# A change to a kernel

A Trainium2 kernel in Tile for eight cores. Each change is traced through the code before it is run; then its result is given, and at the end why.

## The inputs

From the reference program:

~~~python
kernel_name = 'mk_decoder_preln_d1_seqx_r4_195fe3'
~~~

The reference program's inputs, by name, type and shape, before any split over the cores:

~~~text
x: bfloat16 [16, 128, 1024]
ctx_4096: bfloat16 [16, 128, 1024]
L0_attn_Wq: bfloat16 [1024, 1024]
L0_attn_Wk: bfloat16 [1024, 256]
L0_attn_Wv: bfloat16 [1024, 256]
L0_attn_Wo: bfloat16 [1024, 1024]
L0_ffn_W_res: bfloat16 [16, 1024]
L0_ffn_W_pre: bfloat16 [4, 1024]
L0_ffn_W_post: bfloat16 [4, 1024]
L0_ffn_H_res_base: bfloat16 [4, 4]
L0_ffn_H_pre_base: bfloat16 [4]
L0_ffn_H_post_base: bfloat16 [4]
L0_ffn_gate: bfloat16 [1]
L0_ffn_W_branch: bfloat16 [256, 256]
~~~

## The kernel

This version passes the check below.

~~~python
import numpy as np
import ml_dtypes
from concourse import mybir
F32 = mybir.dt.float32
BF = mybir.dt.bfloat16
ALU = mybir.AluOpType
AF = mybir.ActivationFunctionType
X = mybir.AxisListType.X
NEG = -1.0e9
CORES = [list(range(8))]
def input_shard_spec():
    s = (("core_a", "core_b", "hbm"), None, None)
    return {"x": s, "ctx_4096": s}
def _consts():
    n = 128
    t = np.arange(n)
    I = np.eye(n)
    def fwd(freqs, even):
        m = np.zeros((n, n))
        ang = 2 * np.pi * np.outer(t, freqs) / n
        m[:, :64] = np.cos(ang)
        m[:, 64:] = -np.sin(ang)
        if even:
            m[:, 64] = (-1.0) ** t
        return m
    fe = np.arange(64)
    fo = np.arange(64) + 0.5
    Fe, Fo = fwd(fe, True), fwd(fo, False)
    sw = np.concatenate([np.arange(64, 128), np.arange(64)])
    def inv(freqs, even, conj_first, scale):
        g1 = np.zeros((n, n))
        g2 = np.zeros((n, n))
        ang = 2 * np.pi * np.outer(freqs, t) / n
        c, s = np.cos(ang) * 2 / n, np.sin(ang) * 2 / n
        g1[:64], g1[64:] = c, c
        sgn = 1.0 if conj_first else -1.0
        g2[:64], g2[64:] = sgn * s, -sgn * s
        if even:
            g1[0] = 1.0 / n
            g1[64] = (-1.0) ** t / n
            g2[0] = 0
            g2[64] = 0
        return g1 * scale, g2 * scale
    G1, G2 = inv(fe, True, True, 1.0)
    Ge1, Ge2 = inv(fe, True, False, 0.5)
    Go1, Go2 = inv(fo, False, False, 0.5)
    D = I.copy()
    D[127, :] -= 1.0
    sel = np.zeros((n, n))
    sel[127, :] = 1.0
    R = np.zeros((n, n))
    for b in range(4):
        for d in range(16):
            R[b * 32 + d + 16, b * 32 + d] = -1.0
            R[b * 32 + d, b * 32 + d + 16] = 1.0
    invf = 1.0 / (500000.0 ** (np.arange(0, 32, 2) / 32.0))
    ang = np.outer(np.tile(invf, 8), t)
    cos, sin = np.cos(ang), np.sin(ang)
    mN = np.where(t[None, :] > t[:, None], NEG, 0.0)
    mT = mN.T
    first = dict(ident=I, R=R, cos=cos, sin=sin, D=D, Fe=Fe, Fesw=Fe[:, sw], Fo=Fo, Fosw=Fo[:, sw])
    second = dict(mN=mN, mT=mT, G1=G1, G2=G2, Ge1=Ge1, Ge2=Ge2, Go1=Go1, Go2=Go2, sel=sel)
    return first, second
def kernel(tc, ins, outs):
    nc = tc.nc
    V, S, T, G = nc.vector, nc.scalar, nc.tensor, nc.gpsimd
    out = outs[0]
    first, second = _consts()
    pools = []
    def bfarr(d):
        return np.concatenate([d[k] for k in d], axis=1).astype(ml_dtypes.bfloat16)
    import contextlib
    with contextlib.ExitStack() as es:
        cp = es.enter_context(tc.sbuf_pool(name="cp", bufs=1))
        wk = es.enter_context(tc.sbuf_pool(name="wk", bufs=2))
        big = es.enter_context(tc.sbuf_pool(name="big", bufs=1))
        wqp = es.enter_context(tc.sbuf_pool(name="wqp", bufs=2))
        psA = es.enter_context(tc.psum_pool(name="psA", bufs=2))
        psB = es.enter_context(tc.psum_pool(name="psB", bufs=4))
        def pb(dt=F32):
            w = 512 if dt == F32 else 1024
            return psB.tile([128, w], dt, name="pb")
        S.preload_act_table_set("natural_log_exp_and_others")
        x = cp.tile([128, 2, 1024], BF, name="x")
        for b in range(2):
            nc.sync.dma_start(x[:, b], ins["x"][b])
        cst1 = cp.tile([128, 128 * len(first)], BF, name="cst1")
        c1 = nc.inline_tensor(bfarr(first), name="cst_first")
        G.dma_start(cst1[:], c1[:, :])
        cst2 = cp.tile([128, 128 * len(second)], BF, name="cst2")
        c2 = nc.inline_tensor(bfarr(second), name="cst_second")
        C = {}
        for i, k in enumerate(first):
            C[k] = cst1[:, i * 128 : (i + 1) * 128]
        for i, k in enumerate(second):
            C[k] = cst2[:, i * 128 : (i + 1) * 128]
        ident = C["ident"]
        ctx = cp.tile([128, 2, 1024], BF, name="ctx")
        for b in range(2):
            G.dma_start(ctx[:, b], ins["ctx_4096"][b])
        G.dma_start(cst2[:], c2[:, :])
        wkk = cp.tile([128, 8, 256], BF, name="wkk")
        nc.sync.dma_start(wkk[:], ins["L0_attn_Wk"][:, :].rearrange("(a p) n -> p a n", p=128))
        wqv = ins["L0_attn_Wq"][:, :].rearrange("(a p) n -> p a n", p=128)
        wq2 = big.tile([128, 8, 2, 4, 128], BF, name="wq2", offset=16384)
        for a in range(4):
            wq = wqp.tile([128, 2, 1024], BF, name="wq")
            nc.sync.dma_start(wq[:], wqv[:, 2 * a : 2 * a + 2])
            for i in range(2):
                for h in range(2):
                    V.tensor_copy(wq2[:, 2 * a + i, h].rearrange("p j (r d) -> p j r d", r=4), wq[:, i, 512 * h : 512 * h + 512].rearrange("p (r j d) -> p j r d", r=4, j=4))
        wv = cp.tile([128, 8, 256], BF, name="wv")
        nc.sync.dma_start(wv[:], ins["L0_attn_Wv"][:, :].rearrange("(a p) n -> p a n", p=128))
        wo = big.tile([128, 8, 1024], BF, name="wo", offset=0)
        wov = ins["L0_attn_Wo"][:, :].rearrange("(h r j d) n -> r d h j n", h=2, r=4, j=4, d=32)
        for r in range(4):
            for h in range(2):
                nc.sync.dma_start(wo[32 * r : 32 * r + 32, 4 * h : 4 * h + 4], wov[r][:, h])
        wb = cp.tile([128, 2, 256], BF, name="wb")
        nc.sync.dma_start(wb[:], ins["L0_ffn_W_branch"][:, :].rearrange("(a p) n -> p a n", p=128))
        wc = cp.tile([24, 1024], BF, name="wc")
        nc.sync.dma_start(wc[0:16], ins["L0_ffn_W_res"][:, :])
        nc.sync.dma_start(wc[16:20], ins["L0_ffn_W_pre"][:, :])
        nc.sync.dma_start(wc[20:24], ins["L0_ffn_W_post"][:, :])
        base = cp.tile([128, 25], BF, name="base")
        nc.sync.dma_start(base[:, 0:16], ins["L0_ffn_H_res_base"][:, :].flatten().partition_broadcast(128))
        nc.sync.dma_start(base[:, 16:20], ins["L0_ffn_H_pre_base"][:].partition_broadcast(128))
        nc.sync.dma_start(base[:, 20:24], ins["L0_ffn_H_post_base"][:].partition_broadcast(128))
        nc.sync.dma_start(base[:, 24:25], ins["L0_ffn_gate"][:].partition_broadcast(128))
        kz = cp.tile([128, 2, 4, 256], BF, name="kz")
        G.memset(kz[:], 0.0)
        vz = cp.tile([128, 2, 2, 4, 160], BF, name="vz")
        G.memset(vz[:], 0.0)
        oz = cp.tile([128, 4, 160], BF, name="oz")
        G.memset(oz[:], 0.0)
        G.memset(oz[:, :, 0:32], 1.0)
        ozf = oz[:].rearrange("p r c -> p (r c)")
        eps = cp.tile([128, 2], F32, name="eps")
        G.memset(eps[:, 0:1], 1e-5)
        G.memset(eps[:, 1:2], 1.1920929e-07)
        def mm(o, l, r, start, stop, **kw):
            T.matmul(o, l, r, start=start, stop=stop, skip_group_check=True, **kw)
        def ln_stats(src, tag):
            st = wk.tile([128, 2, 6], F32, name="st")
            for h in range(2):
                V.bn_stats(st[:, h], src[:, 512 * h : 512 * h + 512])
            mv = wk.tile([128, 2], F32, name="mv")
            V.bn_aggr(mv[:], st[:])
            lv = wk.tile([128, 1], F32, name="lv")
            S.activation(lv[:], mv[:, 1:2], AF.Ln, bias=eps[:, 0:1])
            rs = wk.tile([128, 1], F32, name="rs" + tag)
            S.activation(rs[:], lv[:], AF.Exp, scale=-0.5)
            nmr = wk.tile([128, 1], F32, name="nmr" + tag)
            V.scalar_tensor_tensor(nmr[:], mv[:, 0:1], -1.0, rs[:], ALU.mult, ALU.mult)
            return mv, rs, nmr
        xT = cp.tile([128, 8, 2, 128], BF, name="xT")
        for b in range(2):
            mv, rs, nmr = ln_stats(x[:, b], "1")
            xh = wk.tile([128, 1024], BF, name="xh", tag="s1")
            V.tensor_scalar(xh[:], x[:, b], rs[:], nmr[:], ALU.mult, ALU.add)
            pt = pb(BF)
            for k in range(8):
                T.transpose(pt[:, 128 * k : 128 * k + 128], xh[:, 128 * k : 128 * k + 128], ident)
            S.copy(xT[:, :, b], pt[:].rearrange("p (k t) -> p k t", k=8))
        Vs = {}
        for nm in ("Fe", "Fesw", "Fo", "Fosw"):
            Vs[nm] = cp.tile([128, 2, 1024], BF, name="V" + nm)
        for b in range(2):
            vp = wk.tile([128, 1024], BF, name="vp", tag="s2")
            for h in range(2):
                sl = slice(512 * h, 512 * h + 512)
                p = pb()
                mm(p[:], C["D"], ctx[:, b, sl], True, True)
                V.tensor_copy(vp[:, sl], p[:])
            for i, nm in enumerate(Vs):
                for h in range(2):
                    sl = slice(512 * h, 512 * h + 512)
                    p = pb()
                    mm(p[:], C[nm], vp[:, sl], True, True)
                    if i % 2:
                        S.copy(Vs[nm][:, b, sl], p[:])
                    else:
                        V.tensor_copy(Vs[nm][:, b, sl], p[:])
        cosb = C["cos"].unsqueeze(1).to_broadcast([128, 4, 128])
        sinb = C["sin"].unsqueeze(1).to_broadcast([128, 4, 128])
        qT = cp.tile([128, 8, 256], BF, name="qT")
        def rope(pq, dst):
            qr = wk.tile([128, 512], BF, name="qr")
            S.copy(qr[:], pq[:])
            q3 = qr[:].rearrange("p (m t) -> p m t", t=128)
            qc = wk.tile([128, 512], BF, name="qc")
            qs = wk.tile([128, 512], BF, name="qs")
            V.tensor_tensor(qc[:].rearrange("p (m t) -> p m t", t=128), q3, cosb, op=ALU.mult)
            V.tensor_tensor(qs[:].rearrange("p (m t) -> p m t", t=128), q3, sinb, op=ALU.mult)
            pr = pb()
            mm(pr[:], ident, qc[:], True, False)
            mm(pr[:], C["R"], qs[:], False, True)
            dst(pr)
        pk = pb()
        for hf in range(2):
            for a in range(8):
                mm(pk[:, 256 * hf : 256 * hf + 256], wkk[:, a, 128 * hf : 128 * hf + 128], xT[:, a].rearrange("p b t -> p (b t)"), a == 0, a == 7)
        def dk(pr):
            for r in range(4):
                o = kz[32 * r : 32 * r + 32, :, r]
                i = pr[32 * r : 32 * r + 32].rearrange("p (h t) -> p h t", h=2)
                if r % 2:
                    S.copy(o, i)
                else:
                    V.tensor_copy(o, i)
        rope(pk, dk)
        for m2 in range(4):
            pq = pb()
            for mi in range(2):
                m = 2 * m2 + mi
                for a in range(8):
                    mm(pq[:, 256 * mi : 256 * mi + 256], wq2[:, a, m // 4, m % 4], xT[:, a].rearrange("p b t -> p (b t)"), a == 0, a == 7)
            def dq(pr, m2=m2):
                S.copy(qT[:, 2 * m2 : 2 * m2 + 2], pr[:].rearrange("p (m t) -> p m t", m=2))
            rope(pq, dq)
        for b in range(2):
            pv = pb()
            for a in range(8):
                mm(pv[:, 0:256], xT[:, a, b], wv[:, a], a == 0, a == 7)
            S.copy(vz[:, b, :, :, 0:32], pv[:, 0:256].rearrange("p (h r d) -> p h r d", h=2, r=4))
        wcT = cp.tile([128, 8, 24], BF, name="wcT")
        pw = pb(BF)
        for k in range(8):
            T.transpose(pw[:, 24 * k : 24 * k + 24], wc[0:24, 128 * k : 128 * k + 128], ident[0:24, 0:24])
        V.tensor_copy(wcT[:], pw[:, 0:192].rearrange("p (k n) -> p k n", k=8))
        g1 = cp.tile([128, 4], F32, name="g1")
        V.tensor_scalar(g1[:, 0:1], base[:, 24:25], -80.0, None, ALU.max)
        S.activation(g1[:, 1:2], g1[:, 0:1], AF.Exp, scale=-1.0)
        V.tensor_scalar(g1[:, 2:3], g1[:, 1:2], 1.0, None, ALU.add)
        V.reciprocal(g1[:, 3:4], g1[:, 2:3])
        gi = cp.tile([128, 16], F32, name="gi")
        G.memset(gi[:], 0.0)
        omg = cp.tile([128, 1], F32, name="omg")
        V.tensor_scalar(omg[:], g1[:, 3:4], -1.0, 1.0, ALU.mult, ALU.add)
        for i in range(4):
            V.tensor_copy(gi[:, 5 * i : 5 * i + 1], omg[:])
        SC = 1.0 / np.sqrt(32.0)
        x1s, Hs, outb = {}, {}, {}
        def attention(b):
            bs = slice(128 * b, 128 * b + 128)
            negm = wk.tile([128, 2, 4, 4], BF, name="negm")
            PT = wk.tile([128, 8, 512], BF, name="PT")
            ctxT = wk.tile([128, 8, 128], BF, name="ctxT")
            mN = C["mN"].unsqueeze(1).to_broadcast([128, 4, 128])
            mT = C["mT"].unsqueeze(1).to_broadcast([128, 4, 128])
            for hf in range(2):
                for j in range(4):
                    p = pb()
                    mm(p[:].rearrange("p (r k) -> p r k", r=4), ident, mN, True, False)
                    mm(p[:].rearrange("p (r k) -> p r k", r=4), qT[:, 4 * hf + j, bs], kz[:, hf, :, bs], False, True)
                    V.tensor_reduce(negm[:, hf, j], p[:].rearrange("p (r k) -> p r k", r=4), axis=X, op=ALU.max, negate=True)
            for hf in range(2):
                for r in range(4):
                    g = 4 * hf + r
                    p = pb()
                    p3 = p[:].rearrange("p (j q) -> p j q", j=4)
                    mm(p3, ident, mT, True, False)
                    mm(p3, kz[:, hf, r, bs], qT[:, 4 * hf : 4 * hf + 4, bs], False, False)
                    for j in range(4):
                        mm(p[:, 128 * j : 128 * j + 128], negm[:, hf, j, r : r + 1].to_broadcast([128, 128]), ident, False, j == 3)
                    S.activation(PT[:, g], p[:], AF.Exp, scale=SC)
                pc = pb()
                ps = pb()
                vzf = vz[:, b, hf].rearrange("p r c -> p (r c)")
                for r in range(4):
                    mm(pc[:], vzf[:, 128 * r : 128 * r + 128], PT[:, 4 * hf + r], r == 0, r == 3)
                    mm(ps[:], ozf[:, 128 * r : 128 * r + 128], PT[:, 4 * hf + r], r == 0, r == 3)
                lns = wk.tile([128, 512], F32, name="lns")
                S.activation(lns[:], ps[:], AF.Ln)
                rin = wk.tile([128, 512], F32, name="rin")
                S.activation(rin[:], lns[:], AF.Exp, scale=-1.0)
                V.tensor_tensor(ctxT[:, 4 * hf : 4 * hf + 4].rearrange("p j q -> p (j q)"), pc[:], rin[:], op=ALU.mult)
            px = psA.tile([128, 1024], F32, name="pa")
            for h in range(2):
                sl = slice(512 * h, 512 * h + 512)
                mm(px[:, sl], ident, x[:, b, sl], True, False)
                for m in range(8):
                    mm(px[:, sl], ctxT[:, m], wo[:, m, sl], False, m == 7)
            mv, rs, nmr = ln_stats(px, "2")
            x2h = wk.tile([128, 1024], BF, name="x2h", tag="s2")
            S.activation(x2h[:], px[:], AF.Identity, bias=nmr[:], scale=rs[:])
            x1 = wk.tile([128, 1024], BF, name="x1")
            V.tensor_copy(x1[:], px[:])
            x1s[b] = (x1, x2h)
        def xattn(b):
            x1, x2h = x1s[b]
            A = wk.tile([128, 1024], BF, name="A")
            Bp = wk.tile([128, 1024], BF, name="Bp")
            for h in range(2):
                sl = slice(512 * h, 512 * h + 512)
                p = pb()
                mm(p[:], C["Fe"], x2h[:, sl], True, True)
                qf = wk.tile([128, 512], BF, name="qf")
                S.copy(qf[:], p[:])
                V.tensor_tensor(A[:, sl], qf[:], Vs["Fe"][:, b, sl], op=ALU.mult)
                V.tensor_tensor(Bp[:, sl], qf[:], Vs["Fesw"][:, b, sl], op=ALU.mult)
            W = wk.tile([128, 1024], BF, name="W")
            for h in range(2):
                p = pb()
                for c in range(4):
                    ct = 4 * h + c
                    cs = slice(128 * ct, 128 * ct + 128)
                    mm(p[:, 128 * c : 128 * c + 128], A[:, cs], C["G1"], True, False)
                    mm(p[:, 128 * c : 128 * c + 128], Bp[:, cs], C["G2"], False, True)
                p3 = p[:].rearrange("p (c l) -> p c l", c=4)
                T9 = wk.tile([128, 4, 9], F32, name="T9")
                R = wk.tile([128, 4, 128], F32, name="R")
                for c in range(4):
                    V.max(T9[:, c, 0:8], p3[:, c])
                    V.match_replace(R[:, c], T9[:, c, 0:8], p3[:, c], -3.0e38)
                V.tensor_reduce(T9[:, :, 8], R[:], axis=X, op=ALU.max)
                d9 = wk.tile([128, 4, 9], F32, name="d9")
                V.tensor_tensor(d9[:], T9[:], T9[:, :, 0:1].to_broadcast([128, 4, 9]), op=ALU.subtract)
                e9 = wk.tile([128, 4, 9], F32, name="e9")
                S.activation(e9[:], d9[:], AF.Exp)
                s9 = wk.tile([128, 4], F32, name="s9")
                V.tensor_reduce(s9[:], e9[:], axis=X, op=ALU.add)
                l9 = wk.tile([128, 4], F32, name="l9")
                S.activation(l9[:], s9[:], AF.Ln)
                nb = wk.tile([128, 4], F32, name="nb")
                V.scalar_tensor_tensor(nb[:], T9[:, :, 0], -1.0, l9[:], ALU.mult, ALU.subtract)
                E = wk.tile([128, 4, 128], BF, name="E")
                for c in range(4):
                    S.activation(E[:, c], p3[:, c], AF.Exp, bias=nb[:, c : c + 1])
                    V.scalar_tensor_tensor(W[:, 512 * h + 128 * c : 512 * h + 128 * c + 128], p3[:, c], T9[:, c, 8:9], E[:, c], ALU.is_ge, ALU.mult)
            WT = wk.tile([128, 1024], BF, name="WT")
            pt = pb(BF)
            for k in range(8):
                T.transpose(pt[:, 128 * k : 128 * k + 128], W[:, 128 * k : 128 * k + 128], ident)
            S.copy(WT[:], pt[:])
            px = psA.tile([128, 1024], F32, name="pa")
            for h in range(2):
                sl = slice(512 * h, 512 * h + 512)
                mm(px[:, sl], ident, x1[:, sl], True, False)
                mm(px[:, sl], C["sel"], ctx[:, b, sl], False, False)
                for f in ("e", "o"):
                    p = pb()
                    mm(p[:], C["F" + f], WT[:, sl], True, True)
                    wf = wk.tile([128, 512], BF, name="wf")
                    S.copy(wf[:], p[:])
                    for i, sw in ((1, ""), (2, "sw")):
                        pr = wk.tile([128, 512], BF, name="pr%d" % i)
                        V.tensor_tensor(pr[:], wf[:], Vs["F" + f + sw][:, b, sl], op=ALU.mult)
                        mm(px[:, sl], C["G%s%d" % (f, i)], pr[:], False, f == "o" and i == 2)
            Hs[b] = px
        def ffn_a(b):
            px = Hs[b]
            mv, rs, nmr = ln_stats(px, "3")
            x3 = wk.tile([128, 1024], BF, name="x3")
            S.activation(x3[:], px[:], AF.Identity, bias=nmr[:], scale=rs[:])
            s3 = wk.tile([128, 4], F32, name="s3")
            V.scalar_tensor_tensor(s3[:, 0:1], mv[:, 1:2], rs[:], rs[:], ALU.mult, ALU.mult)
            S.activation(s3[:, 1:2], s3[:, 0:1], AF.Ln, bias=eps[:, 1:2])
            S.activation(s3[:, 2:3], s3[:, 1:2], AF.Exp, scale=-0.5)
            pt = pb(BF)
            for k in range(8):
                T.transpose(pt[:, 128 * k : 128 * k + 128], x3[:, 128 * k : 128 * k + 128], ident)
            x3T = wk.tile([128, 1024], BF, name="x3T", tag="s1")
            S.copy(x3T[:], pt[:])
            pl = pb()
            for k in range(8):
                mm(pl[:, 0:24], x3T[:, 128 * k : 128 * k + 128], wcT[:, k], k == 0, k == 7)
            L = wk.tile([128, 24], F32, name="L")
            V.scalar_tensor_tensor(L[:], pl[:, 0:24], s3[:, 2:3], base[:, 0:24], ALU.mult, ALU.add)
            L44 = L[:, 0:16].rearrange("p (i j) -> p i j", i=4)
            rm = wk.tile([128, 6], F32, name="rm")
            V.tensor_reduce(rm[:], L[:].rearrange("p (i j) -> p i j", i=6), axis=X, op=ALU.max)
            Z1 = wk.tile([128, 24], F32, name="Z1")
            V.tensor_tensor(Z1[:].rearrange("p (i j) -> p i j", i=6), L[:].rearrange("p (i j) -> p i j", i=6), rm[:].unsqueeze(2).to_broadcast([128, 6, 4]), op=ALU.subtract)
            E1 = wk.tile([128, 24], F32, name="E1")
            S.activation(E1[:, 0:16], Z1[:, 0:16], AF.Exp, scale=10.0)
            S.activation(E1[:, 16:24], Z1[:, 16:24], AF.Exp)
            r1 = wk.tile([128, 6], F32, name="r1")
            V.tensor_reduce(r1[:], E1[:].rearrange("p (i j) -> p i j", i=6), axis=X, op=ALU.add)
            r2 = wk.tile([128, 6], F32, name="r2")
            V.reciprocal(r2[:], r1[:])
            cm = wk.tile([128, 4], F32, name="cm")
            V.tensor_reduce(cm[:], Z1[:, 0:16].rearrange("p (i j) -> p j i", i=4), axis=X, op=ALU.max)
            Z2 = wk.tile([128, 16], F32, name="Z2")
            Z24 = Z2[:].rearrange("p (i j) -> p i j", i=4)
            V.tensor_tensor(Z24, Z1[:, 0:16].rearrange("p (i j) -> p i j", i=4), cm[:].unsqueeze(1).to_broadcast([128, 4, 4]), op=ALU.subtract)
            E2 = wk.tile([128, 16], F32, name="E2")
            S.activation(E2[:], Z2[:], AF.Exp, scale=10.0)
            hpp = wk.tile([128, 8], F32, name="hpp")
            V.tensor_tensor(hpp[:].rearrange("p (i j) -> p i j", i=2), E1[:, 16:24].rearrange("p (i j) -> p i j", i=2), r2[:, 4:6].unsqueeze(2).to_broadcast([128, 2, 4]), op=ALU.mult)
            E3 = wk.tile([128, 16], F32, name="E3")
            V.tensor_tensor(E3[:].rearrange("p (i j) -> p i j", i=4), E2[:].rearrange("p (i j) -> p i j", i=4), r2[:, 0:4].unsqueeze(2).to_broadcast([128, 4, 4]), op=ALU.mult)
            c1 = wk.tile([128, 4], F32, name="c1")
            V.tensor_reduce(c1[:], E3[:].rearrange("p (i j) -> p j i", i=4), axis=X, op=ALU.add)
            c2 = wk.tile([128, 4], F32, name="c2")
            V.reciprocal(c2[:], c1[:])
            P = wk.tile([128, 16], F32, name="P")
            V.tensor_tensor(P[:].rearrange("p (i j) -> p i j", i=4), E3[:].rearrange("p (i j) -> p i j", i=4), c2[:].unsqueeze(1).to_broadcast([128, 4, 4]), op=ALU.mult)
            V.tensor_scalar(P[:], P[:], 1.0e-16, None, ALU.max)
            PI = wk.tile([128, 16], F32, name="PI")
            V.reciprocal(PI[:], P[:])
            P4 = P[:].rearrange("p (i j) -> p i j", i=4)
            PI4 = PI[:].rearrange("p (i j) -> p i j", i=4)
            rr = wk.tile([128, 4, 3], F32, name="rr")
            V.tensor_tensor(rr[:], P4[:, :, 0:3], PI4[:, :, 1:4], op=ALU.mult)
            rri = wk.tile([128, 3], F32, name="rri")
            V.tensor_tensor(rri[:], P4[:, 3, 1:4], PI4[:, 3, 0:3], op=ALU.mult)
            kr = wk.tile([128, 4, 4], F32, name="kr")
            kc = wk.tile([128, 4, 4], F32, name="kc")
            V.memset(kr[:], 0.0)
            V.memset(kc[:], 0.0)
            V.tensor_tensor(kr[:, :, 1:4], rr[:], rri[:].unsqueeze(1).to_broadcast([128, 4, 3]), op=ALU.mult)
            PT4 = P[:].rearrange("p (i j) -> p j i", i=4)
            PIT4 = PI[:].rearrange("p (i j) -> p j i", i=4)
            cc = wk.tile([128, 4, 3], F32, name="cc")
            V.tensor_tensor(cc[:], PT4[:, :, 0:3], PIT4[:, :, 1:4], op=ALU.mult)
            cci = wk.tile([128, 3], F32, name="cci")
            V.tensor_tensor(cci[:], PT4[:, 3, 1:4], PIT4[:, 3, 0:3], op=ALU.mult)
            V.tensor_tensor(kc[:, :, 1:4], cc[:], cci[:].unsqueeze(1).to_broadcast([128, 4, 3]), op=ALU.mult)
            vr = wk.tile([128, 4, 4], F32, name="vr")
            V.tensor_copy(vr[:], P4[:, 3].unsqueeze(1).to_broadcast([128, 4, 4]))
            ab = wk.tile([128, 8], F32, name="ab")
            V.tensor_scalar(ab[:, 0:4], PI4[:, :, 3], P[:, 15:16], None, ALU.mult)
            V.tensor_copy(ab[:, 4:8], PI4[:, 3, :])
            dpre = wk.tile([128, 4, 128], BF, name="dpre")
            dpost = wk.tile([128, 4, 128], BF, name="dpost")
            for n in range(4):
                G.tensor_scalar(dpre[:, n], ident, hpp[:, n : n + 1], None, ALU.mult)
            for n in range(4):
                G.tensor_scalar(dpost[:, n], ident, hpp[:, 4 + n : 5 + n], None, ALU.mult)
            pp = pb()
            for c in range(2):
                for n in range(4):
                    mm(pp[:, 128 * c : 128 * c + 128], x3[:, 256 * n + 128 * c : 256 * n + 128 * c + 128], dpre[:, n], n == 0, n == 3)
            xp = wk.tile([128, 256], BF, name="xp")
            S.copy(xp[:], pp[:, 0:256])
            py = pb()
            for c in range(2):
                mm(py[:, 0:256], xp[:, 128 * c : 128 * c + 128], wb[:, c], c == 0, c == 1)
            y = wk.tile([128, 256], BF, name="y")
            S.copy(y[:], py[:, 0:256])
            for n in range(4):
                mm(px[:, 256 * n : 256 * n + 256], dpost[:, n], y[:], False, False)
            Hs[b] = (px, x3, P, kr, kc, vr, ab)
        def sink_step(b, it):
            px, x3, P, kr, kc, vr, ab = Hs[b]
            s1 = wk.tile([128, 4, 4], F32, name="s1")
            V.tensor_tensor_scan(s1[:].rearrange("p i j -> p (i j)"), kr[:].rearrange("p i j -> p (i j)"), vr[:].rearrange("p i j -> p (i j)"), initial=0.0, op0=ALU.mult, op1=ALU.add)
            ur = wk.tile([128, 4, 4], F32, name="ur")
            V.reciprocal(ur[:], s1[:, :, 3].unsqueeze(1).to_broadcast([128, 4, 4]))
            s2 = wk.tile([128, 4, 4], F32, name="s2")
            V.tensor_tensor_scan(s2[:].rearrange("p i j -> p (i j)"), kc[:].rearrange("p i j -> p (i j)"), ur[:].rearrange("p i j -> p (i j)"), initial=0.0, op0=ALU.mult, op1=ALU.add)
            vn = wk.tile([128, 4, 4], F32, name="vn")
            V.reciprocal(vn[:], s2[:, :, 3].unsqueeze(1).to_broadcast([128, 4, 4]))
            Hs[b] = (px, x3, P, kr, kc, vn, ab)
            Hs[b, "u"] = ur
        def ffn_b(b):
            px, x3, P, kr, kc, vr, ab = Hs[b]
            ur = Hs[b, "u"]
            uv = wk.tile([128, 8], F32, name="uv")
            V.tensor_tensor(uv[:, 0:4], ur[:, 0], ab[:, 0:4], op=ALU.mult)
            V.tensor_tensor(uv[:, 4:8], vr[:, 0], ab[:, 4:8], op=ALU.mult)
            H = wk.tile([128, 4, 4], F32, name="H")
            V.tensor_tensor(H[:], P[:].rearrange("p (i j) -> p i j", i=4), uv[:, 0:4].unsqueeze(2).to_broadcast([128, 4, 4]), op=ALU.mult)
            H2 = wk.tile([128, 4, 4], F32, name="H2")
            V.tensor_tensor(H2[:], H[:], uv[:, 4:8].unsqueeze(1).to_broadcast([128, 4, 4]), op=ALU.mult)
            H3 = wk.tile([128, 16], F32, name="H3")
            V.scalar_tensor_tensor(H3[:], H2[:].rearrange("p i j -> p (i j)"), g1[:, 3:4], gi[:], ALU.mult, ALU.add)
            dg = wk.tile([128, 16, 128], BF, name="dg")
            for k in range(16):
                if k % 5 in (1, 3):
                    S.activation(dg[:, k], ident, AF.Copy, scale=H3[:, k : k + 1])
                else:
                    V.tensor_scalar(dg[:, k], ident, H3[:, k : k + 1], None, ALU.mult)
            ob = mine[:, b]
            for i in range(4):
                for j in range(4):
                    mm(px[:, 256 * i : 256 * i + 256], dg[:, 4 * i + j], x3[:, 256 * j : 256 * j + 256], False, j == 3)
                if i % 2:
                    S.copy(ob[:, 256 * i : 256 * i + 256], px[:, 256 * i : 256 * i + 256])
                else:
                    V.tensor_copy(ob[:, 256 * i : 256 * i + 256], px[:, 256 * i : 256 * i + 256])
        for b in range(2):
            attention(b)
        for b in range(2):
            xattn(b)
        for b in range(2):
            ffn_a(b)
        for it in range(49):
            for b in range(2):
                sink_step(b, it)
        every = big.tile([128, 8, 2, 1024], BF, name="every", offset=0)
        mine = cp.tile([128, 2, 1024], BF, name="mine")
        for b in range(2):
            ffn_b(b)
        with tc.collective(replica_groups=CORES, shared_outs=[every[:]], sems=1) as cc:
            (recv,) = cc.sems
            cc.remote_dma_broadcast_einops(every[:].rearrange("p r b n -> p r (b n)"), mine[:].rearrange("p b n -> p (b n)"), remote_sem=recv, repeat="R p f -> S p R f")
            cc.wait_inc(recv, 16, acquire=[every[:]])
        nc.sync.dma_start(out[:, :, :].rearrange("(r b) p n -> p r b n", b=2), every[:])
~~~

## The check

Each version is built for the chip and then run in the instruction-level simulator with its race detector on. The run must end, and the outputs must be finite and agree with the reference within bounds. A version can fail by a data race, a semaphore race, a deadlock, NaN or inf, wrong values, a read of memory that it has not written, or a refusal by the build. The simulator fills memory that was never written with NaN and refuses most reads of bytes that still belong to an earlier tile. Tile gives a tile its slot at its first write; tiles of one tag take their slots in the order in which the code first writes them, while other ready work may be reordered; a deadlock over slots is found when the kernel is built.

## Change 1, to the kernel above

~~~diff
--- before.py
+++ after.py
@@ -1,6 +1,7 @@
 import numpy as np
 import ml_dtypes
 from concourse import mybir
+from concourse import replica_groups as rg
 F32 = mybir.dt.float32
 BF = mybir.dt.bfloat16
 ALU = mybir.AluOpType
@@ -493,8 +494,17 @@
         mine = cp.tile([128, 2, 1024], BF, name="mine")
         for b in range(2):
             ffn_b(b)
-        with tc.collective(replica_groups=CORES, shared_outs=[every[:]], sems=1) as cc:
-            (recv,) = cc.sems
-            cc.remote_dma_broadcast_einops(every[:].rearrange("p r b n -> p r (b n)"), mine[:].rearrange("p b n -> p (b n)"), remote_sem=recv, repeat="R p f -> S p R f")
-            cc.wait_inc(recv, 16, acquire=[every[:]])
-        nc.sync.dma_start(out[:, :, :].rearrange("(r b) p n -> p r b n", b=2), every[:])
+        orr = out[:, :, :].rearrange("(r b) p n -> b p r n", b=2)
+        with tc.collective(replica_groups=CORES, shared_outs=[every[:]], sems=2) as cc:
+            for b in range(2):
+                for arm in tc.SwitchCoreId([mybir.EngineType.Pool], n=128):
+                    rank = arm.logical % 8
+                    dst = rg.logical_to_physical_core_id(arm.logical - rank, arm.node_id_4)
+                    peer = rg.CoreAddress.from_physical(dst)
+                    mask = rg.get_dma_mask_from_physical(arm.pa.phys, dst)
+                    cc.remote_dma(every[:, rank, b], mine[:, b], remote_sem=cc.sems[b], pid=peer.pnc, routing_id=peer.rid, dma_engine_mask=mask)
+                    if rank == 0:
+                        n = sum(bin(rg.get_dma_mask_from_physical(rg.logical_to_physical_core_id(arm.logical + r, arm.node_id_4), dst)).count("1") for r in range(8))
+                        cc.wait_inc(cc.sems[b], n, acquire=[every[:, :, b]])
+            for b in range(2):
+                nc.sync.dma_start(orr[b], every[:, :, b])
~~~

### Trace

1. The diff, hunk by hunk.
- Hunk 1 imports `replica_groups as rg`. No buffer is touched.
- Hunk 2 removes the single broadcast into `every`, its wait `cc.wait_inc(recv, 16, acquire=[every[:]])` and the single store. It adds the view `orr` of `out`, two semaphores `cc.sems[0..1]`, a per-core switch on the Pool engine, one `cc.remote_dma` per batch from `mine[:, b]` into `every[:, rank, b]` of one core, a wait under `if rank == 0`, and two SP stores from `every[:, :, b]`.

2. Where does each send go? `dst = rg.logical_to_physical_core_id(arm.logical - rank, arm.node_id_4)` with `rank = arm.logical % 8`. For `arm.logical` = 0, 3 and 7, `arm.logical - rank` is 0, 0 and 0; for 13 it is 8. Every core of a group of eight therefore sends to rank 0 of that group and to no other core. The removed call used `repeat="R p f -> S p R f"`, which delivers the block of each rank R to every core S. The all-gather has become a gather.

3. Shapes. `every` is [128, 8, 2, 1024] bf16, so `every[:, rank, b]` is [128, 1024], 2048 bytes a partition at byte (2·rank + b)·2048. Rank 0, b 0 starts at byte 0; rank 3, b 1 at 14336; rank 7, b 1 at 30720 and ends at 32768, the size of the tile. `mine[:, b]` is [128, 1024] bf16 as well. The dtypes agree, both sides are SBUF, and partitions come from dim 0.
`out` has 16 rows `(r b)`. `orr[b]` is [128, 8, 1024] and matches `every[:, :, b]`; row 2r + b takes `every[:, r, b]`, the mapping of the removed store. The two stores name even and odd rows, so they do not overlap. Each store has 128·8 = 1024 runs of 2 KiB, 64 for each of 16 engines, far below the descriptor limit.

4. Is the source written before it is sent? `ffn_b(b)` sets `ob = mine[:, b]` and fills the four column ranges 0:256 to 768:1024 with `V.tensor_copy` and `S.copy`. Both calls of `ffn_b` precede the collective, and Tile tracks the read of `mine[:, b]` by the send. The source is complete on every core.

5. Do the semaphore counts match on rank 0? The wait count is `n`, the sum over r = 0..7 of the set bits of `get_dma_mask_from_physical(logical_to_physical_core_id(arm.logical + r, ...), dst)`. On rank 0, `arm.logical + r` names sender r, and that sender passes `mask = get_dma_mask_from_physical(arm.pa.phys, dst)` for the same pair of cores, so the masks are the same eight values, the send of rank 0 to itself included. The removed wait was 16 for eight senders, two increments a sender; masks of two bits would give n = 16 again. The mask values and the increment rule of `remote_dma` are in lines left out.
The Trainium skill, page "DMA: Bandwidth & Descriptors", warns that transfers in flight on one semaphore can fill each other's count. Here batch 0 uses `cc.sems[0]` and batch 1 uses `cc.sems[1]`, and each wait asks for the total of all eight senders. If each engine of a mask posts one increment, no subset of senders reaches n.

6. Can the waits form a cycle? On rank 0 the Pool stream is send b 0, wait on `sems[0]`, send b 1, wait on `sems[1]`. On ranks 1 to 7 it is send b 0, send b 1, with no `wait_inc`. Each wait of rank 0 needs its own earlier send and seven sends that wait on nothing from rank 0 beyond the entry of the collective. The printed lines hold no cycle.

7. Is the destination free on rank 0? `every` sits at `offset=0` of `big` and covers bytes 0 to 32768, over `wo` (0 to 16384, 8·1024·2 bytes) and `wq2` (16384 to 32768). The last readers are the matmuls on `wo[:, m, sl]` in `attention` and on `wq2` in the q projection. `shared_outs=[every[:]]` still names the whole tile, which is the line that hands those bytes to the peers. The stores of rank 0 follow `acquire=[every[:, :, b]]`, which covers exactly the region each store reads.

8. Which cores run the stores? `for b in range(2): nc.sync.dma_start(orr[b], every[:, :, b])` stands outside the switch, and the switch lists only `mybir.EngineType.Pool`. SP on all eight cores issues both stores, with no condition on rank.

9. Who writes `every` on ranks 1 to 7 before those stores read it? By step 2, every `remote_dma` targets rank 0. On rank 3, the line `cc.remote_dma(every[:, rank, b], ...)` names an address on the peer core, not in its own SBUF. No local instruction writes `every`: there is no memset and no copy. The wait and its acquire are skipped on these ranks. The first store on rank 3 reads `every[:, r, 0]` for r = 0..7. Bytes 0 to 2048 (r = 0) hold rows of `L0_attn_Wo` written under the name `wo`, and bytes from 16384 on (r = 4..7) hold the copies into `wq2`. These bytes were last written for earlier tiles. They are finite weights, so the NaN fill does not apply, and the simulator refuses most reads of bytes that still belong to an earlier tile. Whether the collective marks a shared output as written on entry is in lines left out; if it did, the stores of seven cores would carry weights as results. The printed lines show no write, so the read of stale bytes stands, on seven cores and on every schedule.

10. Remaining places. The stores now lie inside the collective block, and on rank 0 they depend on a wait inside a switch arm; how the builder orders an SP instruction after an acquire in an arm is left out. The Trainium skill does not say whether `wait_inc` is accepted in one arm only. All transposes in this kernel run on TensorE, so no crossbar transpose meets the remote writes. SBUF and PSUM use does not grow.

11. Weighing. Steps 3 to 7 close: shapes, source, counts and the path on rank 0 hold. Steps 8 and 9 give a fault that needs no particular schedule: ranks 1 to 7 store from an `every` that nothing has filled, and its bytes still hold `wo` and `wq2`. Those stores have no wait for remote data, so they should come before rank 0 finishes its waits. A refusal by the build over the switch is possible but unsupported by printed lines, as is a race report on rank 0. Wrong values would follow only if the stale read were let through, and a pass would need that as well as a comparison of rank 0 alone. The forecast is a refused read of memory that still holds another tile's data.

Verdict before the run: it reads memory that it has not written, or goes out of bounds (chance of passing: 17 in 100).

### Result

The version read memory that it had not written, or went out of bounds.

~~~text
concourse.bass_interp.WorkerFailure: Worker process crashed during simulation: 5 (exit code 1)
Worker 5 raised RuntimeError: Attempt to read data for sbuf tensor every_2122 (id: 622) accessed memory that's potentially conflicting with
- wq2_125 (line 106, id: 11)
- wo_152 (line 115, id: 17)
~~~

## Trying a fix

Steps 8 and 9 found this fault: the message names Worker 5 reading `every_2122` over `wq2_125` and `wo_152`, a rank that receives nothing. The repair can keep the stores to the one core whose `every` is filled. A second Pool switch does so, keeps the gather, and leaves both sends ahead of either store.

~~~diff
--- before.py
+++ after.py
@@ -507,4 +507,6 @@
                         n = sum(bin(rg.get_dma_mask_from_physical(rg.logical_to_physical_core_id(arm.logical + r, arm.node_id_4), dst)).count("1") for r in range(8))
                         cc.wait_inc(cc.sems[b], n, acquire=[every[:, :, b]])
-            for b in range(2):
-                nc.sync.dma_start(orr[b], every[:, :, b])
+            for arm in tc.SwitchCoreId([mybir.EngineType.Pool], n=128):
+                if arm.logical % 8 == 0:
+                    for b in range(2):
+                        G.dma_start(orr[b], every[:, :, b])
~~~

Only rank 0 now reads `every`, after the counts announced with its acquires, so no core stores bytes left from `wo` or `wq2`. Seven cores leave `out` unwritten. If the check compares every core, NaN will show there, which is the main risk. Smaller risks are empty arms of the switch and a Pool store inside the collective. The gather addressed to rank 0 alone suggests that its output is the one compared. Chance of passing: 60 in 100.

The patched version passed the check.

The run confirms that the gather passes with the two stores kept to rank 0, and that the check needs no stored `out` from ranks 1 to 7; it was not run on a chip. The patch cures the fault. It gives up the SP queue: both stores are issued from Pool, after both sends. Another place is the existing arm, after `cc.wait_inc` under `if rank == 0`, with `G.dma_start`; that form was not run.

## Why change 1 failed

The rule comes from the message and the check: the simulator refuses most reads of bytes that still belong to an earlier tile, this store's among them. In the original kernel `repeat="R p f -> S p R f"` filled `every` on each core before the store.

By the code (not run on a chip), seven cores would write weight bytes into `out`; whether those bytes reach the result that rank 0 stores is not shown by the printed lines.

The trace in hindsight. The forecast of the trace was right, and steps 8 and 9 decided it.

Step 6 is false in "send b 0, wait on `sems[0]`, send b 1": `cc.wait_inc` by default executes nothing and holds no engine, so Pool runs send b 0, send b 1, and later accesses to the acquired region wait. Its finding of no cycle stands. Step 9's "The wait and its acquire are skipped on these ranks" holds for the line only: a store after the join waits on every core for the largest count over the arms, and the join pads the other arms up to it, so on ranks 1 to 7 that wait passes with no data delivered.

Step 5 rested on unprinted masks; the patched version keeps the same `n` and passes. The first result settles step 9's doubt (`shared_outs` does not mark `every` as written) and step 10's (`wait_inc` in one arm builds).

To carry over. When a broadcast into a shared tile is replaced by sends to one core, list for each rank who writes that tile and who reads it. A store placed after the per-core switch runs on every rank, the ranks that receive nothing included.
